# A change to a kernel

A Trainium2 kernel in raw Bass. Each change is traced through the code before it is run; then its result is given, and at the end why.

## The inputs

From the reference program:

~~~python
kernel_name = 'mk_perceiver_d1_seqx_r2_b5b8dc'
~~~

The reference program's inputs, by name, type and shape:

~~~text
x: float32 [2, 128, 2048]
ctx_4096: float32 [2, 2048, 2048]
L0_xattn_x1_scale: float32 [1]
L0_xattn_x1_zp: float32 [1]
L0_xattn_x2_scale: float32 [1]
L0_xattn_x2_zp: float32 [1]
L0_attn_Wq: float32 [2048, 2048]
L0_attn_Wkv: float32 [2048, 128]
L0_attn_Wo: float32 [2048, 2048]
L0_ffn_qweight: int32 [256, 2048]
L0_ffn_qzeros: int32 [16, 256]
L0_ffn_scales: float32 [16, 2048]
L0_ffn_bias: float32 [2048]
~~~

## The kernel

This version passes the check below. Parts that the changes do not touch are left out, as marked.

~~~python
import numpy as np
import concourse.bass as bass
from concourse import mybir
from contextlib import ExitStack
F32 = mybir.dt.float32
F32R = mybir.dt.float32r
BF16 = mybir.dt.bfloat16
U8 = mybir.dt.uint8
U16 = mybir.dt.uint16
I32 = mybir.dt.int32
ALU = mybir.AluOpType
ACT = mybir.ActivationFunctionType
AXX = mybir.AxisListType.X
P = 128
B = 2
D = 2048
KT = D // P
CH = 512
NCH = D // CH
HEADS = 32
DH = D // HEADS
GRP = 4
PAIRS = KT // GRP
UNITS = B * GRP
EPS = 1e-5
QSHIFT = 128.0
MASKED = -3.0e38
RING = 4
CTX_RING = 2 * RING
Q8 = 8
BITS = 4
GROUPSIZE = 128
QROWS = D * BITS // 32
HALVES = QROWS // P
PACK = 32 // BITS
PER_GROUP = GROUPSIZE // PACK
CTX_TILES = B * KT
GROUPS = D // GROUPSIZE
NPAIR = KT // 2
HALF = P // 2
CORR_AT = (0, 16, 33)
BIAS_AT = (32, 49)
W_Q, W_O, W_F, W_END = 0, 16, 32, 48
USED = list(range(W_O + 3)) + [W_O + 4, W_O + 3] + list(range(W_O + 5, W_END))
def slot_of(w):
    return w % RING if w < W_O else (w - W_O) % (RING + 1)
def before_in_slot(w):
    if w < W_O + RING:
        return w - RING
    return W_O - 1 if w == W_O + RING else w - RING - 1
def slopes():
    start = 2.0 ** (-2.0 ** (-(np.log2(HEADS) - 3)))
    return [float(np.float32(start ** (i + 1))) for i in range(HEADS)]
def perceiver(nc, x, ctx_in, s1, z1, s2, z2, wq, wkv, wo, qweight, qzeros, scales, bias, out):
    ctx_pairs = ctx_in.rearrange("b (t p e) n -> (b t) p e n", p=P, e=2)
    wq_rows = wq.rearrange("(p t) n -> p t n", t=KT)
    wkv_rows = wkv.rearrange("(p t) n -> p t n", t=KT)
    wo_rows = wo.rearrange("(t p) n -> p t n", p=P)
    with ExitStack() as ec:
        def sb(name, shape, dt):
            return ec.enter_context(nc.sbuf_tensor(name, shape, dt))
        def sem(name):
            return ec.enter_context(nc.semaphore(name))
        resid = sb("resid", [P, B, D], F32)
        work = sb("work", [P, B, D], F32)
        with nc.sbuf_tensor("nib_pad", [P, D], F32), nc.sbuf_tensor("nib_a", [P, D], F32) as nib_a, \
                nc.sbuf_tensor("raw_fifth", [P, D], F32) as raw_fifth, \
                nc.sbuf_tensor("corr_r", [P, D], F32R) as corr_r:
            pass
        with nc.sbuf_tensor("corr_pad", [P, 3, D], F32), nc.sbuf_tensor("corr_rows", [P, D], F32) as corr_rows:
            pass
        xt = sb("xt", [P, 2, KT, B * P], F32R)
        xt_hi, xt_lo = xt[:, 0], xt[:, 1]
        with nc.sbuf_tensor("ctx_more", [P, RING, D], F32) as ctx_more:
            pass
        w_hi = sb("w_hi", [P, RING, D], F32R)
        with nc.sbuf_tensor("raw", [P, RING, D], F32) as raw:
            pass
        w_lo = sb("w_lo", [P, RING, D], F32R)
        scale = sb("scale", [P, HALVES, D], F32)
        with nc.sbuf_tensor("a16", [P, B, D], BF16) as a16, nc.sbuf_tensor("a8", [P, B, D], U8) as a8:
            pass
        with nc.sbuf_tensor("kv_pad", [P, D], F32), nc.sbuf_tensor("kv_raw", [P, D], F32) as kv_raw, \
                nc.sbuf_tensor("at", [P, KT, B * P], BF16) as at, nc.sbuf_tensor("q16", [P, 2, D], BF16) as q16:
            pass
        hd = sb("hd", [P, 2, KT, B * P], F32R)
        hd_hi, hd_lo = hd[:, 0], hd[:, 1]
        with nc.sbuf_tensor("q8", [P, Q8, D], U8) as q8:
            pass
        with nc.sbuf_tensor("packed", [P, HALVES, D], I32) as packed:
            pass
        qt = sb("qt", [P, B, CH], F32)
        prob_t = sb("prob_t", [P, 2, 2 * CH], F32)
        k_rep = sb("k_rep", [P, B, 2, P], F32)
        v_rep = sb("v_rep", [P, B, 4, DH], F32)
        with nc.sbuf_tensor("sel", [P, NCH, P], F32R) as sel, nc.sbuf_tensor("colsum_hi", [P, CH], F32R) as colsum_hi, \
                nc.sbuf_tensor("colsum", [P, CH], F32R) as colsum:
            pass
        scale_hi = sb("scale_hi", [P, HALVES, D], BF16)
        kv_t = sb("kv_t", [P, B * P], F32)
        sums_hi = sb("sums_hi", [P, B * P], F32)
        v_rows = sb("v_rows", [P, B, DH], F32)
        slope = sb("slope", [P, GRP, 2], F32)
        kv_scale = sb("kv_scale", [P, 1], F32)
        ident = sb("ident", [P, P], F32)
        ident16 = sb("ident16", [P, P], BF16)
        ones16 = sb("ones16", [P, P], BF16)
        group_sum = sb("group_sum", [P, B, P], F32)
        rsum = sb("rsum", [P, B * P], F32R)
        prm_row = sb("prm_row", [1, 4], F32)
# ... lines 111 to 126 left out
        neg_mx = sb("neg_mx", [P, 2, 8], F32)
        den = sb("den", [P, 2, 8], F32)
        rden = sb("rden", [P, 2, 8], F32)
        part_lo = sb("part_lo", [P, 2], F32)
        part_sum = sb("part_sum", [P, 2, B], F32)
        row_no = sb("row_no", [P, 1], I32)
        lower_row = sb("lower_row", [P, 1], F32)
        sel_at = sb("sel_at", [P, 2, NCH], F32)
        sel_col = sb("sel_col", [P, NCH], F32)
        dif_hi = sb("dif_hi", [P, 1], F32R)
        dif_lo = sb("dif_lo", [P, 1], F32)
        kq = work[:, 0, 0:CH]
        kq_mask = work[:, 0, CH:2 * CH]
        prob_slots = [work[:, 1, 0:D // 2], work[:, 1, D // 2:D], work[:, 0, D // 2:D]]
        corr = corr_rows[:]
        corr_z = nib_a[:]
        corr_up = work[:, 0].bitcast(F32R)
        nib_slots = [nib_a[:], packed[:, 1], work[:, 0]] + [(nib_a[:], work[:, 1], work[:, 0])[m % 3]
                                                           for m in range(3, NPAIR)]
        zraw = kv_t[:].bitcast(I32)
        rsum_t = sums_hi[:]
        kv_hi_t = hd_hi.rearrange("p k m -> p (k m)")[:, 0:D]
        kv_lo_t = hd_hi.rearrange("p k m -> p (k m)")[:, D:2 * D]
        hi_slots = [w_hi[:, s] for s in range(RING)] + [xt_hi.rearrange("p k m -> p (k m)")[:, 0:D]]
        lo_slots = [w_lo[:, s] for s in range(RING)] + [xt_lo.rearrange("p k m -> p (k m)")[:, 0:D]]
        raw_slots = [raw[:, s] for s in range(RING)] + [raw_fifth[:]]
        ctx_slots = [raw[:, s] for s in range(RING)] + [ctx_more[:, s] for s in range(RING)]
        ctx_pair_slots = [t[:, s:s + 2] for t in (raw, ctx_more) for s in (0, 2)]
        bank = ec.enter_context(nc.psum_tensor("bank", [P, 8, CH], F32))
        x_loaded = [sem(f"x_loaded{b}") for b in range(B)]
        prm_loaded = sem("prm_loaded")
        prm_spread = sem("prm_spread")
        wkv_loaded = sem("wkv_loaded")
        ctx_loaded = [sem(f"ctx_loaded{s}") for s in range(CTX_RING // 2)]
        ALONE = 4
        ctx_last = [sem(f"ctx_last{e}") for e in range(ALONE)]
        w_loaded = [sem(f"w_loaded{s}") for s in range(RING + 1)]
        packed_loaded = [sem(f"packed_loaded{h}") for h in range(HALVES)]
        scales_loaded = [sem(f"scales_loaded{h}") for h in range(HALVES)]
        corr_loaded = sem("corr_loaded")
        bias_loaded = sem("bias_loaded")
        k_dup = sem("k_dup")
        v_dup = sem("v_dup")
        v_dup_act = sem("v_dup_act")
        v_out = sem("v_out")
        stored = sem("stored")
        idents_set = sem("idents_set")
        eps_set = sem("eps_set")
        pool_step = sem("pool_step")
        kq_set = sem("kq_set")
        dve_step = sem("dve_step")
        prm_set = sem("prm_set")
        var_set = sem("var_set")
        sd_set = sem("sd_set")
        a16_set = sem("a16_set")
        norm1 = sem("norm1")
        a8_set = sem("a8_set")
        at_done = sem("at_done")
        at_set = sem("at_set")
        ctx_q = sem("ctx_q")
        ctx_c = sem("ctx_c")
        ctx_mm = sem("ctx_mm")
        sel_rows = sem("sel_rows")
        sel_set = sem("sel_set")
# ... lines 191 to 196 left out
        hi_out = sem("hi_out")
        lo_out = sem("lo_out")
        w_hi_set = sem("w_hi_set")
        w_lo_set = sem("w_lo_set")
# ... lines 201 to 239 left out
        COLSUM_BANK = (4, 3)
        CTX_ORDER = ((3, 0, 1, 2), (0, 1, 2, 3))
        AT_BANK = 6
        Q_BANK = ((0, 1), (2, 3), (0, 1), (2, 3))
        KV_BANK = 7
        BLOCK_BANK = 4
        BLK = 32
        O_BANK = ((0, 1), (2, 3), (0, 1), (6, 7))
        HEADS_AT = bank[:, BLOCK_BANK:BLOCK_BANK + 4, 0:B * P]
        def tr_bank(n, g):
            if n == 0:
                return g % 3
            return (1, 2, 3, 5)[g] if n == 1 else 4 * (n % B) + g
        def nibble_values(m, e):
            return nib_slots[m].bitcast(BF16).rearrange("p (n e) -> p n e", e=2)[:, :, e]
        def arrivals(w):
            return 16 * sum(slot_of(v) == slot_of(w) for v in range(w + 1))
        def sum_copies(b):
            at = HALF * b + CORR_AT[1]
            return group_sum[:, b, at:at + 2 * (GROUPS + 1)].rearrange("p (k c) -> p k c", k=2)[:, :, 0:GROUPS]
        def sums_twice(b):
            return group_sum[:, b, HALF * b:HALF * b + GROUPS].unsqueeze(1).to_broadcast([P, 2, GROUPS])
        def slot_free(engine, w):
            if w >= RING:
                engine.wait_ge(w_used, USED.index(before_in_slot(w)) + 1)
        def attention_over(engine):
            engine.wait_ge(lo_out, 4 * B + UNITS)
        @block.sync
        def _(sp):
# ... lines 269 to 280 left out
            def load_granule(rows, base, w):
                slot_free(sp, w)
                n, kq = divmod(w - base, 4)
                sp.dma_start(raw_slots[slot_of(w)].rearrange("p (t n) -> p t n", t=4),
                             rows[:, 4 * kq:4 * kq + 4, n * CH:(n + 1) * CH]).then_inc(w_loaded[slot_of(w)], 16)
            for w in range(W_Q, W_O):
                if w < RING:
                    sp.wait_ge(ctx_q, CTX_TILES - CTX_RING + w + 1)
                if w == RING:
                    sp.wait_ge(a16_set, 2)
                    sp.dma_start(kv_raw[:].rearrange("p (t n) -> p t n", t=KT), wkv_rows).then_inc(wkv_loaded, 16)
                load_granule(wq_rows, W_Q, w)
                if w in (9, 13):
# ... lines 294 to 307 left out
            for at in [HALF * b + s for b in range(B) for s in BIAS_AT]:
                sp.dma_start(corr[at:at + 1, :], bias.unsqueeze(0)).then_inc(bias_loaded, 16)
            for w in range(W_O + 12, W_O + 14):
                load_granule(wo_rows, W_O, w)
# ... lines 312 to 324 left out
        def _(pool):
            steps = [0]
            def link(ins):
                steps[0] += 1
                ins.then_inc(pool_step, 1)
                pool.wait_ge(pool_step, steps[0])
# ... lines 331 to 368 left out
            for r in range(1, 4):
                rows = slice(BLK * r, BLK * r + BLK)
                link(nc.gpsimd.tensor_scalar(kq[rows], kq[rows], 1.0, float(BLK * r), ALU.mult, ALU.add))
            link(nc.gpsimd.tensor_scalar(kq_mask, kq, 0.0, MASKED, ALU.is_gt, ALU.mult))
            nc.gpsimd.tensor_tensor(kq, kq, kq_mask, ALU.add).then_inc(kq_set, 1)
            pool.wait_ge(k_dup, 8)
            pool.wait_ge(w_used, USED.index(W_O - 1) + 1)
# ... lines 376 to 378 left out
        def _(act):
            def sqrt_of(n):
                b = n % B
                act.wait_ge(var_set, n + 1)
                nc.scalar.activation(sd2[:, b:b + 1], mv[:, b, 1:2], ACT.Sqrt, bias=eps_col[:],
                                     scale=0.25).then_inc(sd_set, 1)
            def round_ctx(i):
                if i < CTX_TILES - ALONE:
                    act.wait_ge(ctx_loaded[i // 2 % len(ctx_pair_slots)], 16 * (i // CTX_RING + 1))
                else:
                    act.wait_ge(ctx_last[i - CTX_TILES + ALONE], 16)
                if i >= Q8:
                    act.wait_ge(ctx_c, i - Q8 + 1)
                nc.scalar.activation(q8[:, i % Q8], ctx_slots[i % CTX_RING], ACT.Identity, bias=prm[:, 3:4],
                                     scale=inv[:, 2:3]).then_inc(ctx_q, 1)
            def quantise_rows(b):
                act.wait_ge(norm1, b + 1)
                nc.scalar.activation(a8[:, b], work[:, b, :], ACT.Identity, bias=prm[:, 1:2],
                                     scale=inv[:, 0:1]).then_inc(a8_set, 1)
            def upper(n, g):
                b = n % B
                to = xt_hi if n < B else hd_hi
                act.wait_ge(tr_done, 4 * n + g + 1)
                nc.scalar.activation(to[:, 4 * g:4 * g + 4, b * P:(b + 1) * P],
                                     bank[:, tr_bank(n, g), :].rearrange("p (t m) -> p t m", t=4),
                                     ACT.Copy).then_inc(hi_out, 1)
            def upper_w(i):
                w = USED[i]
                s = slot_of(w)
                act.wait_ge(w_loaded[s], arrivals(w))
                if w < RING:
                    act.wait_ge(ctx_q, CTX_TILES - RING + w + 1)
                nc.scalar.activation(hi_slots[s], raw_slots[s], ACT.Copy).then_inc(w_hi_set, 1)
            def upper_scales(h):
                act.wait_ge(scales_loaded[h], 16 * (GROUPS // HALVES))
                nc.scalar.activation(scale_hi[:, h], scale[:, h], ACT.Copy).then_inc(scale_hi_set, 1)
            def exps(u):
                act.wait_ge(mx_set, u + 1)
                prob = prob_slots[u % 3]
                for h in range(2 * PAIRS):
                    c = slice(h * P, (h + 1) * P)
                    ins = nc.scalar.activation(prob[:, c], prob[:, c], ACT.Exp, scale=-1.0,
                                               bias=neg_mx[:, u % 2, h:h + 1], accum_out=den[:, u % 2, h:h + 1])
                ins.then_inc(exp_done, 1)
            def heads_hi(g):
                act.wait_ge(av_done, g + 1)
                nc.scalar.activation(hd_hi[:, 4 * g:4 * g + 4, :], HEADS_AT, ACT.Copy).then_inc(hi_out, B)
            for i, p in enumerate((s1, z1, s2, z2)):
                act.dma_start(prm_row[0:1, i:i + 1], p.unsqueeze(0)).then_inc(prm_loaded, 16)
            act.wait_ge(eps_set, 1)
            nc.scalar.activation(warm[:], eps_col[:], ACT.Sqrt)
            sqrt_of(0)
            act.wait_ge(prm_set, 1)
            round_ctx(0)
            quantise_rows(0)
            for i in range(1, 11):
                round_ctx(i)
            sqrt_of(1)
            round_ctx(11)
            round_ctx(12)
            quantise_rows(1)
            for i in range(13, KT + 7):
                round_ctx(i)
            sqrt_of(2)
            for i in range(KT + 7, KT + 9):
                round_ctx(i)
            for g in range(2):
                upper(0, g)
            for i in range(KT + 9, CTX_TILES):
                round_ctx(i)
            for w in range(4):
                upper_w(w)
            sqrt_of(3)
            act.wait_ge(wkv_loaded, 16)
            act.wait_ge(at_done, B)
            nc.scalar.activation(kv_hi_t, kv_raw[:], ACT.Copy).then_inc(kv_hi_set, 1)
            for g in range(4):
                upper(1, g)
            upper_w(4)
            upper_w(5)
            act.wait_ge(kv_out, 1)
            for i in range(4):
                for c in range(2):
                    nc.scalar.activation(k_rep[BLK * i:BLK * i + BLK, :, c, :],
                                         kv_t[BLK * c:BLK * c + BLK, :].rearrange("p (b k) -> p b k", b=B),
                                         ACT.Copy).then_inc(k_dup, 1)
            upper_w(6)
            act.wait_ge(v_out, 1)
            for j in range(4):
                for i in range(2, 4):
                    nc.scalar.activation(v_rep[BLK * i:BLK * i + BLK, :, j, :], v_rows[BLK * j:BLK * j + BLK],
                                         ACT.Copy).then_inc(v_dup_act, 1)
            nc.scalar.activation(warm[:], eps_col[:], ACT.Exp)
            for n in range(1, NCH + 1):
                ua, ub = 2 * n - 2, 2 * n - 1
                upper_w(4 * n + 3)
                exps(ua)
                exps(ub)
                upper_w(4 * n + 4)
                upper_w(4 * n + 5)
                heads_hi(n - 1)
                if n < NCH:
                    upper_w(4 * n + 6)
# ... lines 482 to 484 left out
            def less_eight(m):
                act.wait_ge(nib_set, m + 1)
                values = nib_slots[m]
                nc.scalar.activation(values.bitcast(BF16), values.bitcast(U16), ACT.Copy,
                                     bias=-8.0).then_inc(d8_set, 1)
            for w in range(W_O + 6, W_O + 13):
                upper_w(w)
            act.wait_ge(bias_loaded, 16 * 4)
            attention_over(act)
            nc.scalar.activation(corr_up, corr, ACT.Copy).then_inc(corr_hi, 1)
            for w in range(W_O + 13, W_O + 16):
                upper_w(w)
            def group_sums(b, groups):
                for g in groups:
                    rows = work[:, b, g * GROUPSIZE:(g + 1) * GROUPSIZE]
                    ins = nc.scalar.activation(rows, rows, ACT.Copy, accum_out=group_sum[:, b, HALF * b + g:HALF * b + g + 1])
                if g == GROUPS - 1:
                    ins.then_inc(rs_sum, 1)
                    act.wait_ge(rs_sum, b + 1)
                    nc.scalar.activation(sum_copies(b), sums_twice(b), ACT.Copy).then_inc(rs_rows, 1)
            less_eight(0)
            less_eight(1)
            sqrt_of(4)
            for g in range(4):
                upper(2, g)
            act.wait_ge(masks_set, 1)
            group_sums(0, range(12))
            sqrt_of(5)
# ... lines 513 to 520 left out
        def _(dve):
            steps = [0]
            def link(ins):
                steps[0] += 1
                ins.then_inc(dve_step, 1)
                dve.wait_ge(dve_step, steps[0])
            def moments(b, ins):
                link(ins)
                nc.vector.bn_aggr(mv[:, b, :], stats[:, b].rearrange("p c s -> p (c s)")).then_inc(var_set, 1)
            def stats_of(b, n):
                return nc.vector.bn_stats(stats[:, b, n, :], resid[:, b, n * CH:(n + 1) * CH])
            def reciprocal_sd(n):
                b = n % B
                dve.wait_ge(var_set, n + 1)
                nc.vector.tensor_scalar(var4[:, b:b + 1], mv[:, b, 1:2], 0.25, EPS / 4, ALU.mult, ALU.add)
                dve.wait_ge(sd_set, n + 1)
                link(nc.vector.reciprocal(nt[:, 0:1], sd2[:, b:b + 1]))
                link(nc.vector.scalar_tensor_tensor(out=nt[:, 1:2], in0=nt[:, 0:1], scalar=var4[:, b:b + 1],
                                                    in1=sd2[:, b:b + 1], op0=ALU.mult, op1=ALU.add))
                link(nc.vector.reciprocal(rstd[:, b:b + 1], nt[:, 1:2]))
            def normalise(b):
                return nc.vector.tensor_scalar(work[:, b, :], resid[:, b, :], mv[:, b, 0:1], rstd[:, b:b + 1],
                                               ALU.subtract, ALU.mult)
            def normalise_half(b, h):
                work_at, resid_at = (rows[:, b, :].rearrange("m (p t) -> m p t", t=KT)[:, :, KT // 2 * h:KT // 2 * (h + 1)]
                                     for rows in (work, resid))
                return nc.vector.tensor_scalar(work_at, resid_at, mv[:, b, 0:1], rstd[:, b:b + 1],
                                               ALU.subtract, ALU.mult)
            def remainder(n, g):
                b = n % B
                hi, lo = (xt_hi, xt_lo) if n < B else (hd_hi, hd_lo)
                dve.wait_ge(hi_out, 4 * n + g + 1 + (0 if n < B else UNITS))
                nc.vector.tensor_tensor(lo[:, 4 * g:4 * g + 4, b * P:(b + 1) * P],
                                        bank[:, tr_bank(n, g), :].rearrange("p (t m) -> p t m", t=4),
                                        hi[:, 4 * g:4 * g + 4, b * P:(b + 1) * P].bitcast(F32),
                                        ALU.subtract).then_inc(lo_out, 1)
            def first_upper(g):
                dve.wait_ge(tr_done, g + 1)
                dve.wait_ge(hi_out, g)
                nc.vector.tensor_copy(xt_hi[:, 4 * g:4 * g + 4, 0:P],
                                      bank[:, tr_bank(0, g), :].rearrange("p (t m) -> p t m", t=4)).then_inc(hi_out, 1)
            def remainder_w(i):
                s = slot_of(USED[i])
                dve.wait_ge(w_hi_set, i + 1)
                nc.vector.tensor_tensor(lo_slots[s], raw_slots[s], hi_slots[s].bitcast(F32),
                                        ALU.subtract).then_inc(w_lo_set, 1)
            dve.wait_ge(prm_spread, 1)
            link(nc.vector.tensor_copy(prm[:], bank[:, 5, 0:4]))
            link(nc.vector.reciprocal(inv[:], prm[:]))
            link(nc.vector.tensor_scalar(dif[:], prm[:], -1.0, QSHIFT, ALU.mult, ALU.add))
            link(nc.vector.tensor_tensor(ss[:], prm[:, 0:1], prm[:, 2:3], ALU.mult))
            nc.vector.tensor_scalar(kdd[:], dif[:, 1:2], dif[:, 3:4], float(D), ALU.mult, ALU.mult).then_inc(prm_set, 1)
            def selector():
                dve.wait_ge(sel_rows, 2)
                link(nc.vector.tensor_scalar(row_no[:], row_no[:], 16, None, ALU.bitwise_and))
                nc.vector.tensor_scalar(lower_row[:], row_no[:], -1.0 / 16, None, ALU.mult)
                link(nc.vector.tensor_copy(dif_hi[:], dif[:, 1:2]))
                link(nc.vector.tensor_tensor(dif_lo[:], dif[:, 1:2], dif_hi[:].bitcast(F32), ALU.subtract))
                link(nc.vector.tensor_scalar(sel_col[:], sel_at[:, 1], dif_lo[:], None, ALU.mult))
                link(nc.vector.scalar_tensor_tensor(out=sel_col[:], in0=sel_at[:, 0], scalar=dif_hi[:].bitcast(F32),
                                                    in1=sel_col[:], op0=ALU.mult, op1=ALU.add))
                for n in range(NCH):
                    ins = nc.vector.tensor_scalar(sel[:, n, :], ones16[:], sel_col[:, n:n + 1], None, ALU.mult)
                ins.then_inc(sel_set, 1)
            def lower_rows():
                dve.wait_ge(idents_set, 4)
                dve.wait_ge(masks_set, 1)
                halves = ident[:].rearrange("p (b c) -> p b c", b=B)
                for x, (start, stop) in enumerate(((CORR_AT[1], CORR_AT[2]), (CORR_AT[2], BIAS_AT[1]))):
                    link(nc.vector.tensor_reduce(part_sum[:, x, :], halves[:, :, start:stop], AXX, ALU.add))
                    nc.vector.scalar_tensor_tensor(out=part_lo[:, x:x + 1], in0=part_sum[:, x, 0:1], scalar=-1.0,
                                                   in1=part_sum[:, x, 1:2], op0=ALU.mult,
                                                   op1=ALU.subtract).then_inc(part_set, 1)
            def first_moments(b):
                dve.wait_ge(x_loaded[b], 16)
                for n in range(NCH):
                    ins = stats_of(b, n)
                moments(b, ins)
            def normalise_first(b):
                reciprocal_sd(b)
                normalise(b).then_inc(norm1, 1)
            def shift_first(b):
                dve.wait_ge(a8_set, b + 1)
                nc.vector.tensor_scalar(a16[:, b, :], a8[:, b, :], -QSHIFT, None, ALU.add, ALU.add,
                                        accum_out=rowsum[:, b:b + 1]).then_inc(a16_set, 1)
                dve.wait_ge(a16_set, b + 1)
            def add_row_term(b):
                link(nc.vector.tensor_scalar(rowterm[:, b:b + 1], rowsum[:, b:b + 1], dif[:, 3:4], kdd[:],
                                             ALU.mult, ALU.add))
                link(nc.vector.tensor_scalar(rowterm[:, b:b + 1], rowterm[:, b:b + 1], ss[:], None, ALU.mult))
                link(nc.vector.tensor_scalar(resid[:, b, :], resid[:, b, :], rowterm[:, b:b + 1], None, ALU.add))
            def first_t_out(b):
                dve.wait_ge(at_done, b + 1)
                for h in range(2):
                    nc.vector.tensor_copy(at[:, 8 * h:8 * h + 8, b * P:(b + 1) * P],
                                          bank[:, AT_BANK + h, :].bitcast(BF16).rearrange("p (t m) -> p t m", t=8)
                                          ).then_inc(at_set, 1)
            def convert_ctx(i):
                dve.wait_ge(ctx_q, i + 1)
                if i >= 2:
                    dve.wait_ge(ctx_mm, i - 1)
                nc.vector.tensor_scalar(q16[:, i % 2], q8[:, i % Q8], -QSHIFT, None, ALU.add).then_inc(ctx_c, 1)
            def colsums(b):
                dve.wait_ge(ctx_mm, KT * (b + 1))
                link(nc.vector.tensor_copy(colsum_hi[:], bank[:, COLSUM_BANK[b], :]))
                nc.vector.scalar_tensor_tensor(out=colsum[:], in0=colsum_hi[:].bitcast(F32), scalar=lower_row[:],
                                               in1=bank[:, COLSUM_BANK[b], :], op0=ALU.mult,
                                               op1=ALU.add).then_inc(colsum_out, 1)
            def first_residual(b, n):
                c = slice(n * CH, (n + 1) * CH)
                dve.wait_ge(ctx_done, NCH * b + CTX_ORDER[b].index(n) + 1)
                nc.vector.scalar_tensor_tensor(out=resid[:, b, c], in0=bank[:, 4 * b + n, :], scalar=ss[:],
                                               in1=resid[:, b, c], op0=ALU.mult, op1=ALU.add).then_inc(resid1, 1)
            def first_stats(b, n):
                dve.wait_ge(resid1, NCH * b + CTX_ORDER[b].index(n) + 1)
                return stats_of(b, n)
            first_moments(0)
            normalise_first(0)
            selector()
            shift_first(0)
            convert_ctx(0)
            lower_rows()
            first_t_out(0)
            convert_ctx(1)
            convert_ctx(2)
            add_row_term(0)
            for i in range(3, 7):
                convert_ctx(i)
            first_moments(1)
# ... lines 650 to 677 left out
            for g in range(2, 4):
# ... lines 679 to 681 left out
                convert_ctx(KT + 5 + 2 * g)
            for i in range(KT + 12, CTX_TILES):
                convert_ctx(i)
            colsums(1)
# ... lines 686 to 696 left out
            dve.wait_ge(kv_hi_set, 1)
            nc.vector.tensor_tensor(kv_lo_t, kv_raw[:], kv_hi_t.bitcast(F32), ALU.subtract).then_inc(kv_lo_set, 1)
            remainder_w(4)
            remainder_w(5)
            def q_blocks(u):
                n, b = divmod(u, B)
                if b == 0:
                    dve.wait_ge(q_done, n + 1)
                else:
                    dve.wait_ge(w_used, USED.index(W_Q + 4 * n + 3) + 1)
                if u >= 2:
                    dve.wait_ge(score_done, n)
                nc.vector.transpose(qt[:, u % 2, :].rearrange("p (m r q) -> p r m q", m=4, r=4),
                                    bank[:, Q_BANK[n][b], :].rearrange("p (r m d) -> p r m d", r=4, m=4)
                                    ).then_inc(qt_set, 1)
# ... lines 712 to 714 left out
            nc.vector.scalar_tensor_tensor(out=kv_t[:], in0=bank[:, KV_BANK, B * P:2 * B * P], scalar=kv_scale[:],
                                           in1=kv_t[:], op0=ALU.mult, op1=ALU.add).then_inc(kv_out, 1)
            q_blocks(0)
            dve.wait_ge(vt_done, 1)
# ... lines 719 to 726 left out
            def lower_scales(h):
                dve.wait_ge(scale_hi_set, h + 1)
                nc.vector.tensor_tensor(scale[:, h], scale[:, h], scale_hi[:, h], ALU.subtract).then_inc(scale_set, 1)
# ... lines 730 to 744 left out
            def maxima(u):
                dve.wait_ge(score_out, u + 1)
                nc.vector.tensor_reduce(neg_mx[:, u % 2, :], prob_slots[u % 3].rearrange("p (h k) -> p h k", k=P), AXX,
                                        ALU.min).then_inc(mx_set, 1)
            def over_sum(u):
                dve.wait_ge(exp_done, u + 1)
                link(nc.vector.reciprocal(rden[:, u % 2, :], den[:, u % 2, :]))
                heads = prob_slots[u % 3].rearrange("p (h k) -> p h k", k=P)
                nc.vector.tensor_tensor(heads, heads, rden[:, u % 2, :].unsqueeze(2).to_broadcast([P, 2 * PAIRS, P]),
                                        ALU.mult).then_inc(prob_set, 1)
            def prob_blocks(u):
                dve.wait_ge(prob_set, u + 1)
                if u >= 2:
                    dve.wait_ge(av_done, u // B)
                nc.vector.transpose(prob_t[:, u % 2, :], prob_slots[u % 3]).then_inc(prob_t_set, 1)
            def heads_lo(g):
                dve.wait_ge(hi_out, 4 * B + B * (g + 1))
                nc.vector.tensor_tensor(hd_lo[:, 4 * g:4 * g + 4, :], HEADS_AT, hd_hi[:, 4 * g:4 * g + 4, :].bitcast(F32),
                                        ALU.subtract).then_inc(lo_out, B)
            for n in range(1, NCH + 1):
                ua, ub = 2 * n - 2, 2 * n - 1
# ... lines 766 to 788 left out
            def second_residual(n, b):
                c = slice(n * CH, (n + 1) * CH)
                if b == 0:
                    dve.wait_ge(o_done, n + 1)
                else:
                    dve.wait_ge(w_used, USED.index(W_O + 4 * n + 3) + 1)
                nc.vector.tensor_tensor(resid[:, b, c], bank[:, O_BANK[n][b], :], resid[:, b, c],
                                        ALU.add).then_inc(resid2, 1)
                dve.wait_ge(resid2, B * n + b + 1)
                return stats_of(b, n)
            def nibbles(m):
                h, s = divmod(m, 4)
                dve.wait_ge(packed_loaded[h], 16)
                if m in (2, 4):
                    dve.wait_ge(tr_done, 4 * (m // 2 + 2))
                    dve.wait_ge(rs_sum, m // 2)
                elif m >= 3:
                    dve.wait_ge(f_lo_set, 2 * (m - 3) + 2)
                nc.vector.tensor_scalar(nib_slots[m].bitcast(I32), packed[:, h, :], BITS * s, 0x000F000F,
                                        ALU.logical_shift_right, ALU.bitwise_and).then_inc(nib_set, 1)
            def ffn_upper(j):
                m, e = divmod(j, 2)
                dve.wait_ge(d8_set, m + 1)
                slot_free(dve, W_F + j)
                nc.vector.tensor_tensor(hi_slots[slot_of(W_F + j)], nibble_values(m, e), scale_hi[:, m // 4, :],
                                        ALU.mult).then_inc(f_hi_set, 1)
            def ffn_lower(j):
                m, e = divmod(j, 2)
                nc.vector.tensor_tensor(lo_slots[slot_of(W_F + j)], nibble_values(m, e), scale[:, m // 4, :],
                                        ALU.mult).then_inc(f_lo_set, 1)
# ... lines 819 to 829 left out
            remainder_w(W_O + 8)
            link(nc.vector.tensor_scalar(corr_z[rows, :], zi, -1.0, 7.0, ALU.mult, ALU.add))
            remainder_w(W_O + 9)
            nc.vector.tensor_tensor(corr[rows, :], corr[rows, :], corr_z[rows, :], ALU.mult).then_inc(corr_set, 1)
# ... lines 834 to 840 left out
            nc.vector.scalar_tensor_tensor(out=corr_r[:], in0=corr_up.bitcast(F32), scalar=part_lo[:, 0:1],
                                           in1=corr, op0=ALU.mult, op1=ALU.add).then_inc(corr_split, 1)
            remainder_w(W_O + 14)
            nibbles(0)
# ... lines 845 to 867 left out
            for j in range(3, KT):
                ffn_upper(j)
                if j == 3:
# ... lines 871 to 873 left out
                    nc.vector.scalar_tensor_tensor(out=rsum[:], in0=rsum_t, scalar=part_lo[:, 1:2],
                                                   in1=bank[:, 7, 0:B * P], op0=ALU.mult,
                                                   op1=ALU.add).then_inc(rs_out, 1)
                ffn_lower(j)
                if j % 2 == 0 and 3 <= j // 2 + 1 < NPAIR:
                    nibbles(j // 2 + 1)
            for b in range(B):
                for n in range(NCH):
                    c = slice(n * CH, (n + 1) * CH)
                    dve.wait_ge(ffn_done, NCH * b + n + 1)
                    nc.vector.tensor_tensor(resid[:, b, c], bank[:, 4 * b + n, :], resid[:, b, c],
                                            ALU.add).then_inc(final_set, 1)
        @block.tensor
        def _(pe):
            mm = nc.tensor.matmul
            def first_transposes(b):
                pe.wait_ge(a16_set, b + 1)
                for k in range(KT):
                    ins = nc.tensor.transpose(bank[:, AT_BANK + k // 8, :].bitcast(BF16)[:, (k % 8) * P:(k % 8 + 1) * P],
                                              a16[:, b].rearrange("m (t p e) -> m t e p", p=P, e=2)[:, k // 2, k % 2],
                                              ident16[:])
                ins.then_inc(at_done, 1)
            def ctx_tile(b, k):
                i = KT * b + k
                start, stop = k == 0, k == KT - 1
                pe.wait_ge(ctx_c, i + 1)
                for n in range(NCH):
                    mm(bank[:, 4 * b + n, :], at[:, k, b * P:(b + 1) * P], q16[:, i % 2, n * CH:(n + 1) * CH],
                       start=start, stop=False)
                if start and b == 1:
                    pe.wait_ge(resid1, 1)
                for n in range(NCH):
                    r = P // NCH * n
                    ins = mm(bank[r:r + P // NCH, COLSUM_BANK[b], :], ones16[:, 0:P // NCH],
                             q16[:, i % 2, n * CH:(n + 1) * CH], start=start, stop=stop)
                ins.then_inc(ctx_mm, 1)
            def zero_point(b):
                pe.wait_ge(colsum_out, b + 1)
                for n in CTX_ORDER[b]:
                    mm(bank[:, 4 * b + n, :], sel[:, n, :], colsum[:], start=False,
                       stop=True).then_inc(ctx_done, 1)
            def transposes(n, tiles=range(KT)):
                b = n % B
                if n == 1:
                    pe.wait_ge(norm_half, 1)
                else:
                    pe.wait_ge(norm_set, n + 1)
                for t in tiles:
                    g = t // 4
                    if n == 1 and t == KT // 2:
                        pe.wait_ge(norm_set, n + 1)
                    if n < B:
                        rows = work[:, b, :].rearrange("m (p t) -> m t p", t=KT)[:, t, :]
                    else:
                        h, r = divmod(t, PACK)
                        j = r // 2 + 4 * (r % 2)
                        rows = work[:, b, :].rearrange("m (h p j) -> m h j p", h=HALVES, j=PACK)[:, h, j, :]
                    if n == 0 and t == 12:
                        pe.wait_ge(lo_out, 1)
                    if n == 1 and t == 0:
                        pe.wait_ge(colsum_out, B)
                    ins = nc.tensor.transpose(bank[:, tr_bank(n, g), (t % 4) * P:(t % 4 + 1) * P], rows, ident[:])
                    if t % 4 == 3:
                        ins.then_inc(tr_done, 1)
            def three_products(out_bank, x_hi, x_lo, w, c, first, last):
                hi, lo = hi_slots[slot_of(w)], lo_slots[slot_of(w)]
                mm(bank[:, out_bank, :], x_hi, hi[:, c], start=first, stop=False)
                mm(bank[:, out_bank, :], x_hi, lo[:, c], start=False, stop=False)
                return mm(bank[:, out_bank, :], x_lo, hi[:, c], start=False, stop=last)
            def q_by_upper(w, b):
                pe.wait_ge(w_hi_set, w + 1)
                pe.wait_ge(lo_out, 4 * (b + 1))
                if b == 1:
                    pe.wait_ge(resid1, B * NCH)
                for x_part in (xt_hi, xt_lo):
                    for t in range(4):
                        k = 4 * (w - W_Q) + t
                        mm(bank[:, Q_BANK[0][b], :], x_part[:, k, b * P:(b + 1) * P],
                           hi_slots[slot_of(w)][:, t * CH:(t + 1) * CH], start=k == 0 and x_part is xt_hi, stop=False)
            def q_by_lower(w, b):
                if w < 2:
                    pe.wait_ge(w_lo_pool, w + 1)
                else:
                    pe.wait_ge(w_lo_set, w - 1)
                for t in range(4):
                    k = 4 * (w - W_Q) + t
                    ins = mm(bank[:, Q_BANK[0][b], :], xt_hi[:, k, b * P:(b + 1) * P],
                             lo_slots[slot_of(w)][:, t * CH:(t + 1) * CH], start=False, stop=k == KT - 1)
                if b == B - 1:
                    ins.then_inc(w_used, 1)
                elif k == KT - 1:
                    ins.then_inc(q_done, 1)
            def q_granule(w, b, tiles=range(4)):
# ... lines 967 to 970 left out
                for t in tiles:
                    k, m = 4 * kq + t, slice(b * P, (b + 1) * P)
                    ins = three_products(Q_BANK[n][b], xt_hi[:, k, m], xt_lo[:, k, m], w, slice(t * CH, (t + 1) * CH),
                                         k == 0, k == KT - 1)
                if t < 3:
                    return
                if b == B - 1:
                    ins.then_inc(w_used, 1)
                elif kq == 3:
                    ins.then_inc(q_done, 1)
            def kv_by_upper(b):
                pe.wait_ge(kv_hi_set, 1)
                pe.wait_ge(lo_out, 4 * (b + 1))
                pe.wait_ge(resid1, B * NCH)
                m = slice(b * P, (b + 1) * P)
                for k in range(KT):
                    mm(bank[:, KV_BANK, :].rearrange("p (x m) -> p x m", x=2)[:, :, m], kv_hi_t[:, k * P:(k + 1) * P],
                       xt[:, :, k, m], start=b == 0 and k == 0, stop=False)
            def kv_by_lower():
                pe.wait_ge(kv_lo_set, 1)
                for k in range(KT):
                    ins = mm(bank[:, KV_BANK, 0:B * P], kv_lo_t[:, k * P:(k + 1) * P], xt_hi[:, k, :],
                             start=False, stop=k == KT - 1)
                ins.then_inc(kv_done, 1)
            def value_rows():
                pe.wait_ge(kv_out, 1)
                for b in range(B):
                    ins = nc.tensor.transpose(bank[:, KV_BANK, B * P + b * DH:B * P + (b + 1) * DH],
                                              kv_t[DH:P, b * P:(b + 1) * P], ident[DH:P, DH:P])
                ins.then_inc(vt_done, 1)
            def scores(g):
                pe.wait_ge(qt_set, B * (g + 1))
                if g == 0:
                    pe.wait_ge(v_out, 1)
                    pe.wait_ge(k_dup, 8)
                else:
                    pe.wait_ge(lo_out, 4 * B + B * g)
                for b in range(B):
                    heads = qt[:, b, :].rearrange("p (e c m) -> p e c m", e=2, c=2)
                    for e in range(2):
                        for c in range(2):
                            for i in range(4):
                                rows = slice(BLK * i, BLK * i + BLK)
                                ins = mm(bank[:, BLOCK_BANK + i, (2 * b + e) * P:(2 * b + e + 1) * P], heads[rows, e, c],
                                         k_rep[rows, b, c, :], start=c == 0, stop=c == 1)
                ins.then_inc(score_done, 1)
            def attend(g):
# ... lines 1018 to 1021 left out
                for b in range(B):
                    probs = prob_t[:, b, :].rearrange("p (e i j q) -> p e j i q", e=2, i=4, j=4)
                    pe.wait_ge(prob_t_set, B * g + b + 1)
                    for j in range(4):
                        for e in range(2):
                            for r in range(4):
                                rows = slice(BLK * r, BLK * r + BLK)
                                ins = mm(bank[e * DH:(e + 1) * DH, BLOCK_BANK + r, b * P + BLK * j:(b + 1) * P],
                                         v_rep[rows, b, j, :], probs[rows, e, j, j:], start=j == 0, stop=j == 3)
                ins.then_inc(av_done, 1)
            def o_granule(i, b):
# ... lines 1033 to 1035 left out
                if n == 0:
                    pe.wait_ge(lo_out, 4 * B + B * kq + b + 1)
                    if kq == 0:
                        pe.wait_ge(qt_set, B * (NCH - 2) + b + 1)
                elif kq == 0 and n == 1:
                    pe.wait_ge(qt_set, B * (NCH - 1) + b + 1)
                elif kq == 0:
                    pe.wait_ge(lo_out, 4 * B + UNITS)
                    pe.wait_ge(resid2, B * (n - 2) + b + 1)
                for t in range(4):
                    k, m = 4 * kq + t, slice(b * P, (b + 1) * P)
                    ins = three_products(O_BANK[n][b], hd_hi[:, k, m], hd_lo[:, k, m], w, slice(t * CH, (t + 1) * CH),
                                         k == 0, k == KT - 1)
                if b == B - 1:
                    ins.then_inc(w_used, 1)
                elif kq == 3:
                    ins.then_inc(o_done, 1)
            def sums_transposed():
                pe.wait_ge(rs_rows, B)
                pe.wait_ge(lo_out, 4 * B + UNITS + 8)
                for b in range(B):
                    ins = nc.tensor.transpose(bank[:, 7, b * P:(b + 1) * P], group_sum[:, b, :], ident[:])
                ins.then_inc(rs_done, 1)
            def f_part(j, b, n, part):
                left, right = ((hd_hi, hi_slots), (hd_lo, hi_slots), (hd_hi, lo_slots))[part]
                return mm(bank[:, 4 * b + n, :], left[:, j, b * P:(b + 1) * P],
                          right[slot_of(W_F + j)][:, n * CH:(n + 1) * CH],
                          start=part == 0 and j == 0, stop=part == 2 and j == KT - 1)
            def f_by_upper(j, b, chunks=range(NCH)):
                pe.wait_ge(f_hi_set, j + 1)
                pe.wait_ge(lo_out, 4 * B + UNITS + 4 * (b + 1))
                for part in range(2):
                    for n in chunks:
                        f_part(j, b, n, part)
            def f_by_lower(j, b, chunks=range(NCH)):
                pe.wait_ge(f_lo_set, j + 1)
                for n in chunks:
                    ins = f_part(j, b, n, 2)
                if b == B - 1 and n == NCH - 1:
                    ins.then_inc(w_used, 1)
            def f_granule(j, b, chunks=range(NCH)):
                f_by_upper(j, b, chunks)
                f_by_lower(j, b, chunks)
            def f_last_granule(b):
                pe.wait_ge(f_lo_set, KT)
                for n in range(NCH):
                    for part in range(3):
                        ins = f_part(KT - 1, b, n, part)
                    ins.then_inc(ffn_done, 1)
            def correction():
                for n in range(NCH):
                    for b in range(B):
                        rows = slice(b * P // 2, (b + 1) * P // 2)
                        mm(bank[:, 4 * b + n, :], rsum[rows, b * P:(b + 1) * P], corr_r[rows, n * CH:(n + 1) * CH],
                           start=False, stop=False)
            pe.wait_ge(idents_set, 1)
            pe.wait_ge(prm_loaded, 16 * 4)
            mm(bank[:, 5, 0:4], one_cols[:], prm_row[:], start=True, stop=True).then_inc(prm_spread, 1)
            pe.wait_ge(idents_set, 4)
            first_transposes(0)
            pe.wait_ge(at_set, 2)
# ... lines 1097 to 1196 left out
_INS = ['x', 'ctx_4096', 'L0_xattn_x1_scale', 'L0_xattn_x1_zp', 'L0_xattn_x2_scale', 'L0_xattn_x2_zp',
        'L0_attn_Wq', 'L0_attn_Wkv', 'L0_attn_Wo', 'L0_ffn_qweight', 'L0_ffn_qzeros', 'L0_ffn_scales', 'L0_ffn_bias']
def kernel(**inputs):
# ... lines 1200 to 1205 left out
    for name in _INS:
        a = _np.ascontiguousarray(inputs[name])
        arrays[f"in_{name}"] = a
        args.append(nc.dram_tensor(f"in_{name}", a.shape, _mybir.dt.from_np(a.dtype), kind="ExternalInput").ap())
    args.append(nc.dram_tensor("out_x", (B, P, D), _mybir.dt.float32, kind="ExternalOutput").ap())
# ... lines 1211 to 1214 left out
~~~

## The check

Each version is built for the chip and then run in the instruction-level simulator with its race detector on. The run must end, and the outputs must be finite and agree with the reference within bounds. A version can fail by a data race, a semaphore race, a deadlock, NaN or inf, wrong values, a read of memory that it has not written, or a refusal by the build. The simulator fills memory that was never written with NaN and refuses most reads of bytes that still belong to an earlier tile. The race detector takes semaphore waits and drains, with what follows from them, as order. Queue order serves between TensorE's matmuls and transposes, except in the row-tile case below; on another engine it does not order a compute instruction's write after an earlier compute instruction's read, whatever the distance. It also counts as data races, when nothing orders them, two engines on one PSUM bank and 32-partition quadrant, reads included; two matmuls from different row tiles of one tiling mode into one bank and quadrant; and two Pool instructions in which different Q7 cores both read or both write the same 16 partitions, the cores being counted from each operand's start partition. A wait on an engine's compute instruction covers its earlier compute instructions. Most reads of SBUF or PSUM bytes last written under another tensor's name are refused, padding included.

## Change 1, to the kernel above

~~~diff
--- before.py
+++ after.py
@@ -80,7 +80,7 @@
         scale = sb("scale", [P, HALVES, D], F32)
         with nc.sbuf_tensor("a16", [P, B, D], BF16) as a16, nc.sbuf_tensor("a8", [P, B, D], U8) as a8:
             pass
-        with nc.sbuf_tensor("kv_pad", [P, D], F32), nc.sbuf_tensor("kv_raw", [P, D], F32) as kv_raw, \
+        with nc.sbuf_tensor("q16_more", [P, 2, D], BF16) as q16_more, nc.sbuf_tensor("kv_raw", [P, D], F32) as kv_raw, \
                 nc.sbuf_tensor("at", [P, KT, B * P], BF16) as at, nc.sbuf_tensor("q16", [P, 2, D], BF16) as q16:
             pass
         hd = sb("hd", [P, 2, KT, B * P], F32R)
@@ -151,6 +151,9 @@
         lo_slots = [w_lo[:, s] for s in range(RING)] + [xt_lo.rearrange("p k m -> p (k m)")[:, 0:D]]
         raw_slots = [raw[:, s] for s in range(RING)] + [raw_fifth[:]]
         ctx_slots = [raw[:, s] for s in range(RING)] + [ctx_more[:, s] for s in range(RING)]
+        def q16_slot(i):
+            s = i % 2 if i < KT else i % 4
+            return q16[:, s] if s < 2 else q16_more[:, s - 2]
         ctx_pair_slots = [t[:, s:s + 2] for t in (raw, ctx_more) for s in (0, 2)]
         bank = ec.enter_context(nc.psum_tensor("bank", [P, 8, CH], F32))
         x_loaded = [sem(f"x_loaded{b}") for b in range(B)]
@@ -451,6 +454,7 @@
             sqrt_of(3)
             act.wait_ge(wkv_loaded, 16)
             act.wait_ge(at_done, B)
+            act.wait_ge(ctx_mm, CTX_TILES)
             nc.scalar.activation(kv_hi_t, kv_raw[:], ACT.Copy).then_inc(kv_hi_set, 1)
             for g in range(4):
                 upper(1, g)
@@ -617,9 +621,13 @@
                                           ).then_inc(at_set, 1)
             def convert_ctx(i):
                 dve.wait_ge(ctx_q, i + 1)
-                if i >= 2:
+                if 2 <= i < KT + 2:
                     dve.wait_ge(ctx_mm, i - 1)
-                nc.vector.tensor_scalar(q16[:, i % 2], q8[:, i % Q8], -QSHIFT, None, ALU.add).then_inc(ctx_c, 1)
+                elif i >= KT + 4:
+                    dve.wait_ge(ctx_mm, i - 3)
+                elif i >= KT + 2:
+                    dve.wait_ge(at_done, B)
+                nc.vector.tensor_scalar(q16_slot(i), q8[:, i % Q8], -QSHIFT, None, ALU.add).then_inc(ctx_c, 1)
             def colsums(b):
                 dve.wait_ge(ctx_mm, KT * (b + 1))
                 link(nc.vector.tensor_copy(colsum_hi[:], bank[:, COLSUM_BANK[b], :]))
@@ -898,14 +906,14 @@
                 start, stop = k == 0, k == KT - 1
                 pe.wait_ge(ctx_c, i + 1)
                 for n in range(NCH):
-                    mm(bank[:, 4 * b + n, :], at[:, k, b * P:(b + 1) * P], q16[:, i % 2, n * CH:(n + 1) * CH],
+                    mm(bank[:, 4 * b + n, :], at[:, k, b * P:(b + 1) * P], q16_slot(i)[:, n * CH:(n + 1) * CH],
                        start=start, stop=False)
                 if start and b == 1:
                     pe.wait_ge(resid1, 1)
                 for n in range(NCH):
                     r = P // NCH * n
                     ins = mm(bank[r:r + P // NCH, COLSUM_BANK[b], :], ones16[:, 0:P // NCH],
-                             q16[:, i % 2, n * CH:(n + 1) * CH], start=start, stop=stop)
+                             q16_slot(i)[:, n * CH:(n + 1) * CH], start=start, stop=stop)
                 ins.then_inc(ctx_mm, 1)
             def zero_point(b):
                 pe.wait_ge(colsum_out, b + 1)
@@ -1063,9 +1071,10 @@
                           start=part == 0 and j == 0, stop=part == 2 and j == KT - 1)
             def f_by_upper(j, b, chunks=range(NCH)):
                 pe.wait_ge(f_hi_set, j + 1)
-                pe.wait_ge(lo_out, 4 * B + UNITS + 4 * (b + 1))
                 for part in range(2):
                     for n in chunks:
+                        if part == 0:
+                            pe.wait_ge(lo_out, 4 * B + UNITS + 4 * b + max(j // 4, n) + 1)
                         f_part(j, b, n, part)
             def f_by_lower(j, b, chunks=range(NCH)):
                 pe.wait_ge(f_lo_set, j + 1)
~~~

### Trace

1. The diff, hunk by hunk.
- Allocation: the unnamed `kv_pad` [P, D] F32 becomes `q16_more` [P, 2, D] BF16.
- `q16_slot(i)`: `i % 2` for i < 16, then `i % 4`, with slots 2 and 3 in `q16_more`.
- ACT gains `act.wait_ge(ctx_mm, CTX_TILES)` before the `kv_hi_t` write.
- `convert_ctx`: waits are split by i, and the output is `q16_slot(i)`.
- `ctx_tile`: both matmul loops read `q16_slot(i)`.
- `f_by_upper`: one `lo_out` wait becomes one per chunk in part 0, with `max(j // 4, n) + 1`.

2. Addresses. `kv_pad` was 2048 * 4 = 8192 bytes and `q16_more` is 2 * 2048 * 2 = 8192 bytes, so `kv_raw`, `at` and `q16` keep their offsets. The earlier `with` block is closed, so `a16` (8192 bytes) begins at the same place, and `a8` lies over the front of `kv_raw`. `hd` is 2 * 16 * 256 * 4 = 32768 bytes over the four tensors. Its first D columns, `kv_hi_t`, are therefore the bytes of `q16_more`, and `kv_lo_t` is the bytes of `kv_raw`. Three users of the new bytes must be ordered: `a16`, `q16_more`, then `hd`.

3. Slots by hand.
- i = 14: slot 0. i = 15: slot 1.
- i = 16: slot 0, waits `ctx_mm` >= 15, so tile 14 is done. i = 17: slot 1, waits 16, so tile 15 is done.
- i = 18 and 19: slots 2 and 3, first use, wait `at_done` >= 2.
- i = 20: slot 0, waits 17, so tile 16 is done. i = 25: slot 1, waits 22, so tile 21 is done.
- i = 31: slot 3, waits 28, so tile 27 is done.

`ctx_mm` is raised by the last column-sum matmul of a tile, and it covers that tile's earlier ones. The seam between the two rings holds.

4. Is `a16` still being read when i = 18 writes? Its readers are the transposes of `first_transposes(0)` and `(1)`, and the last of each raises `at_done`. The Trainium skill's TensorE page has matmuls starting and completing in program order, so value 2 covers both sets. The DVE's own `a16` write is complete too: `first_transposes(1)` waited `a16_set` >= 2. This orders `a16` before `q16_more`.

5. Can the new `at_done` wait hang? Old i = 18 waited `ctx_mm` >= 17, thus tile (1, 0). That tile reads `at[:, k, P:2P]`, which comes from `first_t_out(1)`, which itself waits `at_done` >= 2. The new wait asks for something the old one already needed. The DVE and PE call sites are partly left out, but their order is not edited.

6. Reading side. `ctx_tile` waits `ctx_c` >= i + 1, and `convert_ctx(i)` fills all 2048 columns of the slot. Tile 18 reads bytes written under `q16_more`. Both operand choices are BF16 SBUF slices [P, 512], as before, so the matmuls stay legal. The `tensor_scalar` output is the same dtype and shape in SBUF.

7. Does `q8` lose an order? ACT rewrites a `q8` slot after `ctx_c` >= i - 7, which counts finished converts. Converts running further ahead only free it sooner. Nothing printed on the DVE leans on the dropped `ctx_mm` values: `colsums(b)` waits `ctx_mm` >= 16 * (b + 1) by itself, `first_t_out` waits `at_done`, and `first_residual` waits `ctx_done`. Bank 3 for the second column sums still has `pe.wait_ge(resid1, 1)`.

8. `kv_hi_t` over `q16_more`. The last readers are tiles 30 and 31 (slots 2 and 3). `act.wait_ge(ctx_mm, CTX_TILES)` is 32, after tile 31, and through `ctx_c` the DVE writes are covered as well. The old `at_done` wait remains. Does ACT block itself? All 32 `round_ctx` calls stand earlier in the ACT stream, so the PE can reach 32. `sqrt_of(3)`, just before, waits `var_set` >= 4; its moments follow the second residual, which needs `ctx_done`, `colsum_out` 2 and so `ctx_mm` 32. No cycle is added.

9. `kv_raw` is loaded after `a16_set` >= 2, when `a8` has been read. It is read under its own name by ACT and the DVE, and its offset is unchanged. `kv_hi_t` is written before its first read through `kv_hi_set`.

10. `f_by_upper`, the counts. `lo_out` gets 8 from the first two remainders and 8 from `heads_lo`, so 16 before normalisation 2. `remainder(2, g)` brings 17 to 20 and `remainder(3, g)` 21 to 24; its own wait on `hi_out` (17 + g, then 21 + g) fits this order. The calls themselves are left out.
- j = 0, b = 0, n = 0: waits 17. n = 3: waits 20.
- j = 5, b = 1, n = 0: 16 + 4 + 1 + 1 = 22.
- j = 15 form: 24 at b = 1.

11. Is each operand ready? Part 0 reads `hd_hi[:, j]` and part 1 `hd_lo[:, j]`, both of group j // 4. `remainder(2 + b, j // 4)` writes the low part and has waited for ACT's high part. `max` includes j // 4, so both are present, and part 1 follows the waits of the same chunks.

12. Is the bank free? `tr_bank(2, g)` is g and `tr_bank(3, g)` is 4 + g. The product writes bank 4 * b + n, which held group g = n. ACT's `upper` and then the DVE's `remainder` read it; the count includes n + 1, so both are finished before `start=True` clears it. Reads still going on touch only later banks, so the PSUM page's collision rule by bank and quadrant is not met.

13. Bank 7 also carries the transposed sums. `sums_transposed` keeps its wait of 16 + 8. Where the PE waits `rs_out` is left out and not edited; chunk n = 3 at b = 1 asks 24, exactly the old value.

14. What hung on the full wait? `f_by_lower` raises `w_used` only with b = 1 and n = 3, after the n = 3 upper part that waited 24. `f_last_granule` has no `lo_out` wait, but granules before it with j = 12 to 14 reach j // 4 = 3. Every new threshold is at most the old one, so no hang arises.

15. Weighing. No fault was found. The riskiest new access is the `q16_more` write at i = 18 over `a16`, closed by `dve.wait_ge(at_done, B)`, with the later `kv_hi_t` overwrite closed by `act.wait_ge(ctx_mm, CTX_TILES)`. The early product into bank 4 * b + n is closed by `max(j // 4, n) + 1`. The forecast is a pass, with the unseen PE and DVE call order as the remaining doubt.

Verdict before the run: it passes the check (chance of passing: 90 in 100).

### Result

The version passed the check.

## Why change 1 passed

A near version failed with a data race:

~~~text
RaceCondition: Single-core race (core 0)
WRITE(a16) without proper synchronization with prior op READ(q16_more) which is PE instruction #110, but this WRITE is only synchronized with PE instructions through #89.
Prior Instruction I-1530 :  PE Matmult out=[dt.float32@bank_set+2048:[[4096, 32], [1, 512]]] in=[dt.bfloat16@q16_more_set+2048:[[4096, 128], [1, 512]], dt.bfloat16@ones16_set:[[128, 128], [1, 32]]] start_tensor_calc=False stop_tensor_calc=False tile_size=(128, 32) tile_position=(0, 0) 
[cut]
~~~

From that version to this one (the hunks that bear on the fault; one other is left out):

~~~diff
--- before.py
+++ after.py
@@ -152,5 +152,7 @@
         raw_slots = [raw[:, s] for s in range(RING)] + [raw_fifth[:]]
         ctx_slots = [raw[:, s] for s in range(RING)] + [ctx_more[:, s] for s in range(RING)]
-        q16_slots = [t[:, s] for t in (q16, q16_more) for s in range(2)]
+        def q16_slot(i):
+            s = i % 2 if i < KT else i % 4
+            return q16[:, s] if s < 2 else q16_more[:, s - 2]
         ctx_pair_slots = [t[:, s:s + 2] for t in (raw, ctx_more) for s in (0, 2)]
         bank = ec.enter_context(nc.psum_tensor("bank", [P, 8, CH], F32))
@@ -620,7 +622,11 @@
             def convert_ctx(i):
                 dve.wait_ge(ctx_q, i + 1)
-                if i >= len(q16_slots):
-                    dve.wait_ge(ctx_mm, i - len(q16_slots) + 1)
-                nc.vector.tensor_scalar(q16_slots[i % len(q16_slots)], q8[:, i % Q8], -QSHIFT, None, ALU.add).then_inc(ctx_c, 1)
+                if 2 <= i < KT + 2:
+                    dve.wait_ge(ctx_mm, i - 1)
+                elif i >= KT + 4:
+                    dve.wait_ge(ctx_mm, i - 3)
+                elif i >= KT + 2:
+                    dve.wait_ge(at_done, B)
+                nc.vector.tensor_scalar(q16_slot(i), q8[:, i % Q8], -QSHIFT, None, ALU.add).then_inc(ctx_c, 1)
             def colsums(b):
                 dve.wait_ge(ctx_mm, KT * (b + 1))
@@ -901,5 +907,5 @@
                 pe.wait_ge(ctx_c, i + 1)
                 for n in range(NCH):
-                    mm(bank[:, 4 * b + n, :], at[:, k, b * P:(b + 1) * P], q16_slots[i % len(q16_slots)][:, n * CH:(n + 1) * CH],
+                    mm(bank[:, 4 * b + n, :], at[:, k, b * P:(b + 1) * P], q16_slot(i)[:, n * CH:(n + 1) * CH],
                        start=start, stop=False)
                 if start and b == 1:
@@ -908,5 +914,5 @@
                     r = P // NCH * n
                     ins = mm(bank[r:r + P // NCH, COLSUM_BANK[b], :], ones16[:, 0:P // NCH],
-                             q16_slots[i % len(q16_slots)][:, n * CH:(n + 1) * CH], start=start, stop=stop)
+                             q16_slot(i)[:, n * CH:(n + 1) * CH], start=start, stop=stop)
                 ins.then_inc(ctx_mm, 1)
             def zero_point(b):
~~~

The easiest place to break is the memory under `q16_more`. It starts where `a16` starts, and both are 8192 bytes per partition, so slot 3 has the bytes of `a16[:, 1]`. That part of `a16` is written only by `shift_first(1)`, while batch 0's context tiles are still running.

The near version used all four slots from the start. Its message names a read at `q16_more_set+2048`, which is slot 3, with output at `bank_set+2048`, which is bank 4, the column-sum bank of batch 0. Instruction #110 is likely tile 11, and #89 the end of tile 8: one spread matmul, 16 transposes and 8 matmuls per tile give these numbers. The wait of `convert_ctx(12)`, `ctx_mm` 9, covers just that far, so the `a16` write was unordered with the slot 3 read.

Here `s = i % 2 if i < KT else i % 4` keeps batch 0 out of `q16_more`. Its first write is tile 18, behind `dve.wait_ge(at_done, B)`, which covers both sets of transposes that read `a16`. Later, `act.wait_ge(ctx_mm, CTX_TILES)` orders `kv_hi_t` after the last tile. The deciding rule comes from the message: an engine's write must be synchronised with another engine's earlier reads of the same bytes, under whatever tensor name. No chip run is shown.

The trace in hindsight. The forecast was right, by the right cause. Steps 3 and 4 decided it: first use of slots 2 and 3 at tiles 18 and 19, after `at_done` reaches 2. Step 8 closed the other end, with 32 column-sum completions before `kv_hi_t`. No step in it fails. The recounts agree: 8192 and 32768 bytes, `ctx_mm` 17 at tile 20 and 28 at tile 31, `lo_out` 17, 20, 22 and 24.

Steps 5, 8, 10 and 13 lean partly on call order or an `rs_out` wait that is left out. The pass settles the doubt about that order in the simulator; a chip run is not run.

To carry over. When a staging ring is widened into bytes that an earlier tensor still uses, check both that tensor's last write and its last read against the first use of each new slot, and the ring's last read against the tensor that follows there.
